# AdaLN block with a test-time-training scan and a routed mixture of experts: PSUM bank assignment, padding rows of the expert scatter, and in-place second layer norm

A Trainium2 kernel in raw Bass, reviewed for correctness before it was run.

## The reference

~~~python
import numpy as np
import jax
import jax.numpy as jnp
def _softmax(x, axis=-1):
    return jax.nn.softmax(x, axis=axis)
def _gelu(x):
    return jax.nn.gelu(x, approximate=True)
def _silu(x):
    return jax.nn.silu(x)
def _sigmoid(x):
    return jax.nn.sigmoid(x)
def _layernorm(x, axis=-1, eps=1e-05):
    m = jnp.mean(x, axis=axis, keepdims=True)
    v = jnp.var(x, axis=axis, keepdims=True)
    return (x - m) / jnp.sqrt(v + eps)
def _scatter_add(tgt, idx, src, axis=0):
    return tgt.at[idx].add(src)
def _segment_sum(src, seg, n):
    return jax.ops.segment_sum(src, seg, n)
kernel_name = 'mk_adaln_d1_jaxref_r8_97f226'
def setup_inputs(seed: int=0):
    np.random.seed(seed)
    _w = jnp.asarray
    def _L0_attn_setup():
        import jax, jax.numpy as jnp
        import numpy as np
        LR = 0.001
        def _mlp(params, h):
            W1, b1, W2, b2 = params
            return jax.nn.silu(h @ W1 + b1) @ W2 + b2
        key = jax.random.key(seed)
        ks = jax.random.split(key, 6)
        B, S, D = (8, 256, 128)
        sc = 1.0 / np.sqrt(D)
        x = jax.random.normal(ks[0], (B, S, D), dtype=jnp.float32)
        W_Q = jax.random.normal(ks[1], (D, D), dtype=jnp.float32) * sc
        W_KV = jax.random.normal(ks[2], (D, 2 * D), dtype=jnp.float32) * sc
        W1 = jax.random.normal(ks[3], (D, D), dtype=jnp.float32) * sc
        b1 = jnp.zeros((D,), dtype=jnp.float32)
        W2 = jax.random.normal(ks[4], (D, D), dtype=jnp.float32) * sc
        b2 = jnp.zeros((D,), dtype=jnp.float32)
        return {'x': x, 'W_Q': W_Q, 'W_KV': W_KV, 'W1': W1, 'b1': b1, 'W2': W2, 'b2': b2}
    _L0_attn_in = _L0_attn_setup()
    def _L0_ffn_setup():
        import jax, jax.numpy as jnp
        import numpy as np
        import math
        D_MODEL, D_FF, N_EXPERTS, TOP_K, N_SHARED = (128, 512, 8, 2, 1)
        B, T = (4, 128)
        SCALE = 1.0 / math.sqrt(N_SHARED + TOP_K / N_EXPERTS)
        key = jax.random.key(seed)
        ks = jax.random.split(key, 10)
        s1 = 1.0 / math.sqrt(D_MODEL)
        s2 = 1.0 / math.sqrt(D_FF)
        return {'x': jax.random.normal(ks[0], (B, T, D_MODEL), dtype=jnp.float32), 'w_router': jax.random.normal(ks[1], (N_EXPERTS, D_MODEL), dtype=jnp.float32) * s1, 'W1': jax.random.normal(ks[2], (N_EXPERTS, D_FF, D_MODEL), dtype=jnp.float32) * s1, 'b1': jax.random.normal(ks[3], (N_EXPERTS, D_FF), dtype=jnp.float32) * 0.02, 'W2': jax.random.normal(ks[4], (N_EXPERTS, D_MODEL, D_FF), dtype=jnp.float32) * s2, 'b2': jax.random.normal(ks[5], (N_EXPERTS, D_MODEL), dtype=jnp.float32) * 0.02, 'Ws1': jax.random.normal(ks[6], (D_FF, D_MODEL), dtype=jnp.float32) * s1, 'bs1': jax.random.normal(ks[7], (D_FF,), dtype=jnp.float32) * 0.02, 'Ws2': jax.random.normal(ks[8], (D_MODEL, D_FF), dtype=jnp.float32) * s2, 'bs2': jax.random.normal(ks[9], (D_MODEL,), dtype=jnp.float32) * 0.02}
    _L0_ffn_in = _L0_ffn_setup()
    _L0_c = _w((lambda *s: np.random.randn(*s).astype(np.float32) * 0.05)(4, 128))
    _L0_wmod = _w((lambda *s: np.random.randn(*s).astype(np.float32) * 0.05)(128, 6 * 128) * 128 ** (-0.5))
    _d = {'L0_attn_x': _L0_attn_in['x'], 'L0_attn_W_Q': _L0_attn_in['W_Q'], 'L0_attn_W_KV': _L0_attn_in['W_KV'], 'L0_attn_W1': _L0_attn_in['W1'], 'L0_attn_b1': _L0_attn_in['b1'], 'L0_attn_W2': _L0_attn_in['W2'], 'L0_attn_b2': _L0_attn_in['b2'], 'L0_ffn_w_router': _L0_ffn_in['w_router'], 'L0_ffn_W1': _L0_ffn_in['W1'], 'L0_ffn_b1': _L0_ffn_in['b1'], 'L0_ffn_W2': _L0_ffn_in['W2'], 'L0_ffn_b2': _L0_ffn_in['b2'], 'L0_ffn_Ws1': _L0_ffn_in['Ws1'], 'L0_ffn_bs1': _L0_ffn_in['bs1'], 'L0_ffn_Ws2': _L0_ffn_in['Ws2'], 'L0_ffn_bs2': _L0_ffn_in['bs2'], 'L0_c': _L0_c, 'L0_wmod': _L0_wmod}
    _x0 = _d['L0_attn_x']
    _d['L0_attn_x'] = jax.random.normal(jax.random.fold_in(jax.random.key(seed), 1), (4, 1024, 128), dtype=_x0.dtype)
    del _x0
    return _d
def reference(L0_attn_x, L0_attn_W_Q, L0_attn_W_KV, L0_attn_W1, L0_attn_b1, L0_attn_W2, L0_attn_b2, L0_ffn_w_router, L0_ffn_W1, L0_ffn_b1, L0_ffn_W2, L0_ffn_b2, L0_ffn_Ws1, L0_ffn_bs1, L0_ffn_Ws2, L0_ffn_bs2, L0_c, L0_wmod):
    def _L0_attn_ref(x, W_Q, W_KV, W1, b1, W2, b2):
        import jax, jax.numpy as jnp
        import numpy as np
        LR = 0.001
        def _mlp(params, h):
            W1, b1, W2, b2 = params
            return jax.nn.silu(h @ W1 + b1) @ W2 + b2
        kv = x @ W_KV
        k, v = jnp.split(kv, 2, axis=-1)
        k = jnp.swapaxes(k, 0, 1)
        v = jnp.swapaxes(v, 0, 1)
        def loss_fn(params, k_t, v_t):
            return jnp.mean((_mlp(params, k_t) - v_t) ** 2)
        def step(params, kvt):
            k_t, v_t = kvt
            g = jax.grad(loss_fn)(params, k_t, v_t)
            new_params = tuple((p - LR * gp for p, gp in zip(params, g)))
            return (new_params, None)
        params, _ = jax.lax.scan(step, (W1, b1, W2, b2), (k, v))
        q = x @ W_Q
        return _mlp(params, q)
    def _L0_ffn_ref(x, w_router, W1, b1, W2, b2, Ws1, bs1, Ws2, bs2):
        import jax, jax.numpy as jnp
        import numpy as np
        import math
        D_MODEL, D_FF, N_EXPERTS, TOP_K, N_SHARED = (128, 512, 8, 2, 1)
        B, T = (4, 128)
        SCALE = 1.0 / math.sqrt(N_SHARED + TOP_K / N_EXPERTS)
        logits = jnp.einsum('btd,ed->bte', x, w_router)
        probs = jax.nn.softmax(logits, axis=-1)
        vals, idx = jax.lax.top_k(probs, TOP_K)
        gates = jnp.sum(jax.nn.one_hot(idx, N_EXPERTS, dtype=x.dtype) * vals[..., None], axis=-2)
        hs = jax.nn.gelu(jnp.einsum('btd,fd->btf', x, Ws1) + bs1)
        acc = jnp.einsum('btf,df->btd', hs, Ws2) + bs2
        h = jax.nn.gelu(jnp.einsum('btd,efd->btef', x, W1) + b1)
        y = jnp.einsum('btef,edf->bted', h, W2) + b2
        acc = acc + jnp.einsum('bted,bte->btd', y, gates)
        return SCALE * acc
    x = L0_attn_x
    mod = (_silu(L0_c) @ L0_wmod).reshape(L0_c.shape[0], 6, 1, -1)
    sa, ca, ga, sb, cb, gb = (mod[:, 0], mod[:, 1], mod[:, 2], mod[:, 3], mod[:, 4], mod[:, 5])
    ga = (2 * (ga >= 0) - 1) * jnp.maximum(jnp.abs(ga), 0.25)
    gb = (2 * (gb >= 0) - 1) * jnp.maximum(jnp.abs(gb), 0.25)
    h = _layernorm(x, axis=-1) * (1 + ca) + sa
    x = x + ga * _L0_attn_ref(h, L0_attn_W_Q, L0_attn_W_KV, L0_attn_W1, L0_attn_b1, L0_attn_W2, L0_attn_b2)
    h = _layernorm(x, axis=-1) * (1 + cb) + sb
    x = x + gb * _L0_ffn_ref(h, L0_ffn_w_router, L0_ffn_W1, L0_ffn_b1, L0_ffn_W2, L0_ffn_b2, L0_ffn_Ws1, L0_ffn_bs1, L0_ffn_Ws2, L0_ffn_bs2)
    return x
_drawn_inputs = setup_inputs
def setup_inputs(seed=0):
    import zlib
    import numpy as np
    out = dict(_drawn_inputs(seed))
    spreads = {'L0_attn_b1': (0.0, 0.558), 'L0_attn_b2': (0.0, 0.332)}
    factors = {'L0_attn_W_KV': 8.0,
     'L0_ffn_b1': 42.401,
     'L0_ffn_b2': 28.111,
     'L0_ffn_bs1': 8.0,
     'L0_ffn_bs2': 8.0}
    for name, (base, spread) in spreads.items():
        noise = np.random.default_rng([zlib.crc32(name.encode()), seed]).standard_normal(out[name].shape)
        drawn = base * np.exp(spread * noise) if base else spread * noise
        out[name] = jnp.asarray(drawn.astype(out[name].dtype))
    for name, factor in factors.items():
        out[name] = (out[name] * factor).astype(out[name].dtype)
    return out
~~~

## The kernel before

This version failed with a data race:

~~~text
PsumBankConflict: PSUM bank conflict (core 0): DVE READ(bank3) and the earlier PE WRITE(bank3) both use PSUM bank 3, partitions 0-31, and nothing orders them: the earlier instruction is PE instruction #8 and engine DVE is only synchronized with PE instructions through #4. Two engines may not access one 2048-byte PSUM bank within the same 32-partition quadrant at the same time, reads included and whether or not their bytes overlap (here partitions 0-127 on PE and 0-127 on DVE): the bank is one single-ported RAM per partition and the hardware does not arbitrate. On trn2 the NEFF runs to completion and NRT reports TRAINIUM_NC_ERROR_TYPE_PSUM_COLLISION (NRT_EXEC_COMPLETED_WITH_ERR, code 1004), a colliding read can return corrupted data and a colliding Activation or DVE write is mostly dropped; measured for every pairing of a PE write, an Activation read or write and a DVE read or write in one block, clean across quadrants and across banks. Order the two with a semaphore wait, or put them on different banks. (neuron-cc's scheduler fences such pairs, in a pass concourse does not run; Tile serializes the accesses to each PSUM bank.)
Prior Instruction I-186 :  PE Matmult out=[dt.float32@bank3_set+256:[[512, 128], [1, 128]]] in=[dt.float32@wmod_set+512:[[768, 128], [1, 128]], dt.float32@scB_set:[[128, 128], [1, 128]]] start_tensor_calc=True stop_tensor_calc=True tile_size=(128, 128) tile_position=(0, 0) 
[cut]
~~~

Parts that the change does not touch are left out, as marked.

~~~python
from contextlib import ExitStack
import concourse.bass as bass
from concourse import mybir
ACT = mybir.ActivationFunctionType
ALU = mybir.AluOpType
F32 = mybir.dt.float32
BF16 = mybir.dt.bfloat16
F32R = mybir.dt.float32r
I32 = mybir.dt.int32
AX_X = mybir.AxisListType.X
P = 128
B, S, D = 4, 1024, 128
STEPS = P // B
CH = S // STEPS
E, F = 8, 512
FT = F // P
GRP = 4
NG = CH // GRP
TOK = GRP * P
LR = 0.001
KAPPA = LR * 2.0 / (B * D)
SCALE = (1 + 2 / E) ** -0.5
EPS = 1e-5
N_H = 3
TOL = 2.0 ** -10
TS = 2 * P
SH = TS
SUB = TS // P
SLAB = 2 * F + FT + D
N_TILES = (2 * B * S) // TS + E - 1
CAP = B * S
N_SH = B * S // SH
XS_ROWS = -(-(E * CAP + (E - 1) * TS) // (8 * P)) * 8 * P
YS_ROWS = 2 * B * S + 2 * P
ROW = D + 4
N_TAB = E + E + E * E + CAP // TS + N_TILES + CH + 8
def program(nc, x, w_q, w_kv, w1, b1, w2, b2, w_router,
            s_w1t, s_b1, s_w2t, s_b2, cond, w_mod, slabs, ident_in, before_in, lower_in, tabs_in, xs, ys, out):
    with ExitStack() as ctx:
        ctx.enter_context(nc.allow_non_contiguous_dma(reason="small transposed operands"))
        def sb(name, shape, dt=F32):
            return ctx.enter_context(nc.sbuf_tensor(name, shape, dt))
        scan_sems, spent = ExitStack(), []
        def sem(name):
            return ctx.enter_context(nc.semaphore(name))
        def scan_sem(name):
            spent.append(scan_sems.enter_context(nc.semaphore(name)))
            return spent[-1]
        bank = [ctx.enter_context(nc.psum_tensor(f"bank{i}", [P, 512], F32)) for i in range(8)]
        bankb = [t[:, :].bitcast(BF16) for t in bank]
# ... lines 51 to 102 left out
        def phase(stack):
            return lambda name, shape, dt=F32: stack.enter_context(nc.sbuf_tensor(name, shape, dt))
# ... lines 105 to 174 left out
        with ExitStack() as stack, block() as blk:
# ... lines 176 to 204 left out
            def _(act):
                for dst, src in ((condT[:, :], cond.rearrange("b d -> d b")), (wmod[:, :], w_mod),
# ... lines 207 to 209 left out
                                 (b2c[:, :], b2.rearrange("(d o) -> d o", o=1))):
                    act.dma_start(dst, src).then_inc(s_small, 16)
                act.wait_ge(s_small, 160)
                nc.scalar.activation(scT[:, :], condT[:, :], ACT.Silu).then_inc(sc_ready, 1)
# ... lines 214 to 220 left out
            def _(pe):
                pe.wait_ge(sc_ready, 2)
                for i, n in enumerate((0, 1, 3, 4)):
                    mm = pe.matmul(bank[3][:, i * B:(i + 1) * B], wmod[:, n * D:(n + 1) * D], scT[:, :], start=True, stop=True)
                mm.then_inc(mod_ready, 1)
                lhs = scB[:, :, :].rearrange("p b t -> p (b t)")
                for i, n in enumerate((2, 5)):
                    pe.matmul(bank[2][:, i * D:(i + 1) * D], lhs, wmod[:, n * D:(n + 1) * D], start=True, stop=True)
                for i, n in enumerate((3, 4)):
                    pe.matmul(bank[3][:, (i + 1) * D:(i + 2) * D], lhs, wmod[:, n * D:(n + 1) * D], start=True, stop=True)
                pe.transpose(bank[2][:, 2 * P:3 * P], W2[:, :], ident[:, :])
                pe.transpose(bank[2][:, 3 * P:4 * P], wq[:, :], ident[:, :]).then_inc(mod_ready, 1)
                pe.sem_inc(ln1.tr, 2)
                with pe.Fori(0, NG // 2) as pair:
                    for k in range(2):
                        ln1.transpose(pe, pair * 2, k)
            @blk.vector
            def _(dve):
                for half in range(2):
                    dve.wait_ge(s_x[half], 16 * B)
                    with dve.Fori(half * NG // 2, (half + 1) * NG // 2) as g:
                        for j in range(GRP):
                            c = g * GRP + j
                            dve.bn_stats(stats[:, c, :], xr[:, c, :]).then_inc(bn_ready, 1)
                dve.wait_ge(bn_ready, CH)
                ln1.vector_stats(dve)
# ... lines 247 to 249 left out
                for n in (1, 3):
                    dve.tensor_scalar(modT[:, n, :], modT[:, n, :], 1.0, None, ALU.add).then_inc(modT_ready, 1)
                ln1.vector(dve)
                dve.tensor_copy(identb[:, :], ident[:, :])
                dve.wait_ge(s_b, 16 * 5)
                dve.tensor_copy(lowerb[:, :], mkh[:, :]).then_inc(set_ready, 1)
                dve.wait_ge(set_ready, 2)
                dve.tensor_scalar(mk[:, :], before[:, :], -KAPPA, None, ALU.mult)
                dve.tensor_scalar(mkh[:, :], before[:, :], -KAPPA / 2, None, ALU.mult)
                dve.tensor_scalar(b1h[:, :], b1c[:, :], 0.5, None, ALU.mult)
                dve.wait_ge(mod_ready, 2)
                dve.tensor_copy(gate[:, :, :].rearrange("p m d -> p (m d)"), bank[2][:, 0:2 * D]).then_inc(gate_done, 1)
                dve.tensor_copy(sbrow[:, :], bank[3][:, D:2 * D])
                dve.tensor_scalar(cbrow[:, :], bank[3][:, 2 * D:3 * D], 1.0, None, ALU.add)
                dve.tensor_copy(W2T[:, :], bank[2][:, 2 * P:3 * P])
                dve.tensor_copy(wqT[:, :], bank[2][:, 3 * P:4 * P])
                dve.wait_ge(gate_done, 1)
                dve.tensor_scalar(gtm[:, 0, :, :], gate[:, :, :], 0.0, 2.0, ALU.is_ge, ALU.mult).then_inc(gate_done, 1)
                dve.scalar_tensor_tensor(out=gtm[:, 1, :, :], in0=gate[:, :, :], scalar=-1.0, in1=gate[:, :, :],
                                         op0=ALU.mult, op1=ALU.max).then_inc(gate_done, 1)
                dve.wait_ge(gate_done, 3)
                dve.tensor_scalar(gtm[:, 1, :, :], gtm[:, 1, :, :], 0.25, None, ALU.max).then_inc(gate_done, 1)
                dve.wait_ge(gate_done, 4)
                dve.scalar_tensor_tensor(out=gate[:, :, :], in0=gtm[:, 0, :, :], scalar=-1.0,
                                         in1=gtm[:, 1, :, :], op0=ALU.add, op1=ALU.mult).then_inc(gate_done, 1)
                dve.wait_ge(gate_done, 5)
                dve.tensor_scalar(gate[:, 1, :], gate[:, 1, :], SCALE, None, ALU.mult)
                for m, (hi, lo) in enumerate(((w1H, w1L), (w2H, w2L))):
                    dve.wait_ge(w_hi, m + 1)
# ... lines 279 to 281 left out
        RING = 4
        kv = [psb(f"kv{i}", [P, 2 * P]) for i in range(RING)]
        krow = [psb(f"krow{i}", [P, P]) for i in range(RING)]
        G = [psb(f"G{i}", [P, P]) for i in range(RING)]
# ... lines 286 to 298 left out
        HZ, HY, HF, HG, LA, LB, LC, LD = (bank[i] for i in range(8))
        LAb, LBb = bankb[4], bankb[5]
        with block() as blk:
# ... lines 302 to 315 left out
            def _(sp):
                sp.wait_ge(fill_ready, 1)
                for i in range(XS_ROWS // (8 * P)):
                    sp.dma_start(xs[i * 8 * P:(i + 1) * 8 * P, :].rearrange("(p q) w -> p (q w)", q=8),
                                 fill[:, :, :].rearrange("p q w -> p (q w)")).then_inc(s_fill, 16)
                sp.wait_ge(s_fill, 16 * (XS_ROWS // (8 * P)))
            @blk.tensor
            def _(pe):
                def mm(dst, lhs, rhs, start, stop):
                    return pe.matmul(dst, lhs, rhs, start=start, stop=stop, skip_group_check=True)
                def q_proj(q):
# ... lines 327 to 633 left out
            def _(dve):
                def stt(dst, a, s, b, o0, o1):
                    return dve.scalar_tensor_tensor(out=dst, in0=a, scalar=s, in1=b, op0=o0, op1=o1)
                def q_G_(q, r):
# ... lines 638 to 706 left out
                def h_new2(c):
                    dve.wait_ge(h_U2, c + 1)
                    for w, u in ((W2[:, :], HG[:, 0:P]), (W2T[:, :], HG[:, P:2 * P]), (b2c[:, :], HG[:, 2 * P:2 * P + 1])):
                        stt(w, u, -KAPPA, w, ALU.mult, ALU.add).then_inc(h_W2, 1)
                dve.tensor_copy(W1L[:, :], W1[:, :]).then_inc(l_W1, 1)
                for dst, src in ((b1L, b1c), (b1hL, b1h)):
                    dve.tensor_copy(dst[:, :], src[:, :]).then_inc(l_b1, 1)
                for dst, src in ((W2L, W2), (W2TL, W2T), (b2L, b2c)):
                    dve.tensor_copy(dst[:, :], src[:, :]).then_inc(l_W2, 1)
                dve.tensor_copy(fill[:, :, D], cut["dump"]).then_inc(fill_ready, 1)
                dve.sem_inc(h_W1, 1)
                dve.sem_inc(h_b1, 2)
                dve.sem_inc(h_W2, 3)
                q_G_(0, 0)
                q_G_(1, 1)
                for j in range(2):
                    l_Ga(0, j)
                    l_e1(0, 0, j)
                    l_u_(0, j)
# ... lines 726 to 828 left out
        with block() as blk:
# ... lines 830 to 841 left out
            def _(sp):
                with sp.If(holding(sp) < 4 * P):
                    for dst, src in ((W1[:, :], w1), (W2[:, :], w2), (b1c[:, :], b1.rearrange("(d o) -> d o", o=1)),
                                     (b2c[:, :], b2.rearrange("(d o) -> d o", o=1))):
                        sp.dma_start(dst, src).then_inc(s_again, 16)
            @blk.tensor
            def _(pe):
# ... lines 849 to 884 left out
            def _(dve):
                with dve.If(holding(dve) < 4 * P):
                    dve.wait_ge(w2t_again, 1)
                    dve.tensor_copy(W2T[:, :], bank[0][:, 0:P]).then_inc(w2t_copied, 1)
                    dve.tensor_scalar(b1h[:, :], b1c[:, :], 0.5, None, ALU.mult).then_inc(w2t_copied, 1)
                    dve.wait_ge(w2t_copied, 2)
                    dve.sem_inc(w_step, 6)
# ... lines 892 to 919 left out
        with ExitStack() as stack, block() as blk:
# ... lines 921 to 975 left out
            def _(dve):
                dve.tensor_scalar(diag[:, :], ident[:, :], b2c[:, 0:1], None, ALU.mult).then_inc(d_ready, 1)
                dve.sem_inc(o_used, 2)
                dve.wait_ge(b_ready, 1)
# ... lines 980 to 1001 left out
            def _(pool):
                pool.sem_inc(x1_ready, 2)
                pool.wait_ge(gab_ready, 1)
                with pool.Fori(0, NG) as g:
                    xs = xr[:, bass.ts(g, GRP), :]
                    pool.tensor_tensor(xs, xs, gab[:, :].unsqueeze(1).broadcast_to([P, GRP, D]), ALU.add).then_inc(xg_ready, 1)
                pool.wait_ge(xg_ready, NG)
                with pool.Fori(0, NG // 2) as pair:
                    for k in range(2):
                        g = pair * 2 + k
                        pool.wait_ge(o_used, g + 3)
                        xs = xr[:, bass.ts(g, GRP), :]
                        pool.tensor_tensor(xs, t1[k][:, :, :], xs, ALU.add).then_inc(x1_ready, 1)
        scan_sems.close()
        tail = ExitStack()
        hrow = phase(tail)("hrow", [P, CH, ROW])
        with ExitStack() as stack, block() as blk:
            psb = phase(stack)
            hst = [psb(f"hst{i}", [P, GRP, D]) for i in range(2)]
            lg, zs, eq, wide, sel1, sel2 = (psb(n, [P, CH, E]) for n in ("lg", "zs", "eq", "wide", "sel1", "sel2"))
            selb = psb("selb", [P, CH, E], BF16)
            top1, top2, rk1, rk2, gap, rsum, slotf = (psb(n, [P, CH]) for n in "top1 top2 rk1 rk2 gap rsum slotf".split())
            cnt, need, last = (psb(n, [P, E]) for n in ("cnt", "need", "last"))
            over = psb("over", [P, E, CAP // TS])
            tri = psb("tri", [P, E, E])
            past = psb("past", [P, N_TILES, E])
            first, rowf = psb("first", [P, N_TILES]), psb("rowf", [P, N_TILES])
            ln2 = LayerNorm("ln2", 2)
# ... lines 1030 to 1072 left out
                act.wait_ge(step, 9)
                nc.scalar.activation(gap[:, :], gap[:, :], ACT.Exp).then_inc(ex_ready, 1)
            @blk.vector
            def _(dve):
                ln2.vector_stats(dve)
                ln2.refine(dve)
                def centre(g):
                    for j in range(GRP):
                        c = g * GRP + j
                        dve.scalar_tensor_tensor(out=hst[g % 2][:, j, :], in0=xr[:, c, :], scalar=mean[:, c:c + 1], in1=cbrow[:, :],
                                                 op0=ALU.subtract, op1=ALU.mult).then_inc(centred, 1)
                def place(g):
                    dve.wait_ge(centred, (g + 1) * GRP)
                    for j in range(GRP):
                        c = g * GRP + j
                        dve.scalar_tensor_tensor(out=hrow[:, c, 0:D], in0=hst[g % 2][:, j, :], scalar=rstd[:, c:c + 1], in1=sbrow[:, :],
                                                 op0=ALU.mult, op1=ALU.add).then_inc(placed, 1)
                centre(0)
                for g in range(NG):
                    if g + 1 < NG:
                        centre(g + 1)
                    place(g)
                n = [0]
                def link(ins):
                    ins.then_inc(step, 1)
                    n[0] += 1
                    dve.wait_ge(step, n[0])
                bc = lambda t: t[:, :].unsqueeze(2).broadcast_to([P, CH, E])
                row = lambda name: cut[name].unsqueeze(1).broadcast_to([P, CH, E])
                dve.wait_ge(lg_copied, 1)
                link(dve.tensor_reduce(top1[:, :], lg[:, :, :], AX_X, ALU.max))
# ... lines 1104 to 1133 left out
                link(dve.tensor_tensor(over[:, :, :], cnt[:, :].unsqueeze(2).broadcast_to([P, E, CAP // TS]),
                                       cut["step"].unsqueeze(1).broadcast_to([P, E, CAP // TS]), ALU.is_gt))
                link(dve.tensor_reduce(need[:, :], over[:, :, :], AX_X, ALU.add))
                link(dve.tensor_tensor(tri[:, :, :], need[:, :].unsqueeze(1).broadcast_to([P, E, E]),
                                       cut["tri"].rearrange("p (a b) -> p a b", b=E), ALU.mult))
                link(dve.tensor_reduce(last[:, :], tri[:, :, :], AX_X, ALU.add))
                link(dve.tensor_tensor(past[:, :, :], cut["tile"].unsqueeze(2).broadcast_to([P, N_TILES, E]),
                                       last[:, :].unsqueeze(1).broadcast_to([P, N_TILES, E]), ALU.is_ge))
                link(dve.tensor_reduce(etab[:, :], past[:, :, :], AX_X, ALU.add))
                link(dve.tensor_tensor(past[:, :, :], past[:, :, :], need[:, :].unsqueeze(1).broadcast_to([P, N_TILES, E]), ALU.mult))
                link(dve.tensor_reduce(first[:, :], past[:, :, :], AX_X, ALU.add))
                link(dve.tensor_tensor(rowf[:, :], cut["tile"], first[:, :], ALU.subtract))
                link(dve.tensor_scalar(rowf[:, :], rowf[:, :], float(TS), None, ALU.mult))
                link(dve.scalar_tensor_tensor(out=rowf[:, :], in0=etab[:, :], scalar=float(CAP), in1=rowf[:, :],
                                              op0=ALU.mult, op1=ALU.add))
                dve.tensor_copy(row_i[:, :], rowf[:, :])
                dve.tensor_scalar(e_i[:, :], etab[:, :], float(E - 1), None, ALU.min)
        RX = 4
        HALF = FT // 2
        with block() as blk:
            psb = phase(tail)
            hgH, hgL = ([psb(f"{n}{i}", [P, SH], F32R) for i in range(2)] for n in ("hgH", "hgL"))
            hx = [psb(f"hx{i}", [P, HALF, SH]) for i in range(2)]
            hhH, hhL = ([psb(f"{n}{i}", [P, FT, SH], F32R) for i in range(2)] for n in ("hhH", "hhL"))
            yT = [psb(f"yT{i}", [P, SH]) for i in range(2)]
            ysh = psb("ysh", [P, SUB, D])
            xt = [psb(f"xt{i}", [P, SUB, ROW]) for i in range(RX)]
            slab = [psb(f"slab{i}", [P, SLAB]) for i in range(3)]
            hg = [psb(f"hg{i}", [P, TS]) for i in range(2)]
            hid = [psb(f"hid{i}", [P, FT, TS]) for i in range(2)]
            yb = [psb(f"yb{i}", [P, SUB, D]) for i in range(2)]
            yo = [psb(f"yo{i}", [P, SUB, D]) for i in range(RX)]
            other = psb("other", [P, SUB])
            gt = [psb(f"gt{i}", [P, SUB]) for i in range(RX)]
            dst = [psb(f"dst{i}", [P, SUB], I32) for i in range(RX)]
            yg = [psb(f"yg{i}", [P, GRP, 2 * D]) for i in range(RX)]
            s_disp = sem("s_disp")
            s_xt, s_sc, s_yg = ([sem(f"{n}{i}") for i in range(RX)] for n in ("s_xt", "s_sc", "s_yg"))
            s_slab = [sem(f"s_slab{i}") for i in range(3)]
            hgH_ready, hgL_ready = sem("hgH_ready"), sem("hgL_ready")
            u_ready, x_ready, hi_ready, h_ready = sem("up_ready"), sem("gelu_ready"), sem("hi_ready"), sem("hid_ready")
            y_ready, yt_ready, ty_ready, post_ready = sem("down_ready"), sem("yt_ready"), sem("ty_ready"), sem("post_ready")
            sh_ready, meta_step, meta_ready = sem("sh_ready"), sem("meta_step"), sem("meta_ready")
            sum_ready, scaled_ready, fin_ready, s_out = sem("sum_ready"), sem("scaled_ready"), sem("fin_ready"), sem("s_out")
            e_tx, e_hg, e_u, e_x, e_y, e_yb, e_yo = (sem(f"e_{n}") for n in "tx hg u x y yb yo".split())
            TX, TY = 6, 7
            out_v = [out[b].rearrange("(c t) d -> t c d", t=STEPS) for b in range(B)]
            ys_v = ys[0:2 * B * S, :].rearrange("(c p k) d -> p c (k d)", p=P, k=2)
            def store(sp, g):
                sp.wait_ge(fin_ready, g + 1)
                for b in range(B):
                    sp.dma_start(out_v[b][:, g * GRP:(g + 1) * GRP, :],
                                 xr[b * STEPS:(b + 1) * STEPS, g * GRP:(g + 1) * GRP, :]).then_inc(s_out, 16)
            def u_half(t, n):
                return bank[2 * (t % 2) + n // HALF][:, (n % HALF) * SH:(n % HALF + 1) * SH]
            def turned_half(t):
                return bank[TY][:, (t % 2) * SH:(t % 2 + 1) * SH]
            def e_half(j, n):
                return bank[2 * (j % 2) + n // HALF][:, (n % HALF) * TS:(n % HALF + 1) * TS]
            def fed(j):
                return bank[TX][:, (j % 2) * TS:(j % 2 + 1) * TS]
            @blk.sync
            def _(sp):
                def weights(j):
                    if j >= 3:
                        sp.wait_ge(e_yb, j - 2)
                    e = sp.value_load(e_i[0:1, j:j + 1], min_val=0, max_val=E - 1)
                    sp.dma_start(slab[j % 3][:, :], slabs[:, bass.ds(e, 1), :].rearrange("p o w -> p (o w)")).then_inc(s_slab[j % 3], 16)
                for j in range(3):
                    weights(j)
                sp.wait_ge(s_disp, 16 * 2 * CH)
                for j in range(N_TILES):
                    if j >= RX:
                        sp.wait_ge(e_tx, j - RX + 1)
                        sp.wait_ge(meta_ready, j - RX + 1)
                    row = sp.value_load(row_i[0:1, j:j + 1], min_val=0, max_val=XS_ROWS - TS)
                    sp.dma_start(xt[j % RX][:, :, :], xs[bass.ds(row, TS), :].rearrange("(s p) w -> p s w", p=P)).then_inc(s_xt[j % RX], 16)
                    if j >= RX:
                        weights(j - 1)
                weights(N_TILES - 1)
                for r in range(RX):
                    sp.wait_ge(s_sc[r], 16 * SUB * len(range(r, N_TILES, RX)))
                for g in range(NG):
                    if g >= RX:
                        sp.wait_ge(fin_ready, g - RX + 1)
                    sp.dma_start(yg[g % RX][:, :, :], ys_v[:, g * GRP:(g + 1) * GRP, :]).then_inc(s_yg[g % RX], 16)
                    if g >= RX - 1:
                        store(sp, g - RX + 1)
# ... lines 1222 to 1225 left out
            def _(pe):
                def up(t):
                    pe.wait_ge(hgL_ready, t + 1)
                    if t >= 2:
                        pe.wait_ge(x_ready, FT * (t - 1))
                    for n in range(FT):
                        for m, (w, h) in enumerate(((w1H, hgH), (w1H, hgL), (w1L, hgH))):
# ... lines 1233 to 1235 left out
                def down(t):
                    if t >= 2:
                        pe.wait_ge(yt_ready, t - 1)
                    for n in range(FT):
                        pe.wait_ge(h_ready, 2 * t + n // HALF + 1)
                        for m, (w, h) in enumerate(((w2H, hhH), (w2H, hhL), (w2L, hhH))):
                            mm = pe.matmul(bank[4 + t % 2][:, 0:SH], w[:, n, :], h[t % 2][:, n, :],
                                           start=(n == 0 and m == 0), stop=(n == FT - 1 and m == 2))
                    mm.then_inc(y_ready, 1)
                def turn(t):
                    pe.wait_ge(yt_ready, t + 1)
                    if t >= 2:
                        pe.wait_ge(post_ready, t - 1)
                    for s in range(SUB):
                        tr = pe.transpose(turned_half(t)[:, s * P:(s + 1) * P], yT[t % 2][:, s * P:(s + 1) * P], ident[:, :])
                    tr.then_inc(ty_ready, 1)
                def feed(j):
                    pe.wait_ge(s_xt[j % RX], 16 * (j // RX + 1))
                    if j >= 2:
                        pe.wait_ge(e_hg, j - 1)
                    for s in range(SUB):
                        tr = pe.transpose(fed(j)[:, s * P:(s + 1) * P], xt[j % RX][:, s, 0:D], ident[:, :])
                    tr.then_inc(e_tx, 1)
                def e_up(j):
                    pe.wait_ge(s_slab[j % 3], 16 * (j // 3 + 1))
                    pe.wait_ge(e_hg, j + 1)
                    if j >= 2:
                        pe.wait_ge(e_x, FT * (j - 1))
                    for n in range(FT):
                        pe.matmul(e_half(j, n), slab[j % 3][:, n * P:(n + 1) * P], hg[j % 2][:, :],
                                  start=True, stop=True).then_inc(e_u, 1)
                def e_down(j):
                    if j >= 2:
                        pe.wait_ge(e_yb, j - 1)
                    for s in range(SUB):
                        for n in range(FT):
                            if s == 0:
                                pe.wait_ge(e_x, FT * j + n + 1)
                            mm = pe.matmul(bank[4 + j % 2][:, s * D:(s + 1) * D], hid[j % 2][:, n, s * P:(s + 1) * P],
                                           slab[j % 3][:, F + n * P:F + (n + 1) * P], start=(n == 0), stop=(n == FT - 1))
                    mm.then_inc(e_y, 1)
                up(0)
                for t in range(N_SH):
                    if t + 1 < N_SH:
                        up(t + 1)
                    if t:
                        turn(t - 1)
                    down(t)
                turn(N_SH - 1)
                pe.wait_ge(x_ready, FT * N_SH)
                feed(0)
                feed(1)
                e_up(0)
                for j in range(N_TILES):
                    if j + 2 < N_TILES:
                        feed(j + 2)
                    if j + 1 < N_TILES:
                        e_up(j + 1)
                    e_down(j)
            @blk.scalar
            def _(act):
                def high(t):
                    if t >= 2:
                        act.wait_ge(u_ready, 2 * (t - 1))
                    src = hT[:, t * SUB:(t + 1) * SUB, :].rearrange("p c t -> p (c t)")
                    nc.scalar.copy(hgH[t % 2][:, :], src).then_inc(hgH_ready, 1)
                def gelu(t):
                    for n in range(FT):
                        a = n // HALF
                        act.wait_ge(u_ready, 2 * t + a + 1)
                        if t:
                            act.wait_ge(h_ready, 2 * (t - 1) + a + 1)
                        nc.scalar.activation(hx[a][:, n % HALF, :], u_half(t, n),
                                             ACT.Gelu_apprx_tanh, bias=sb1[:, n:n + 1]).then_inc(x_ready, 1)
                def evacuate(t):
                    act.wait_ge(y_ready, t + 1)
                    if t >= 2:
                        act.wait_ge(ty_ready, t - 1)
                    nc.scalar.activation(yT[t % 2][:, :], bank[4 + t % 2][:, 0:SH], ACT.Identity,
                                         bias=bs2T[:, 0:1]).then_inc(yt_ready, 1)
                def e_gelu(j):
                    if j >= 2:
                        act.wait_ge(e_y, j - 1)
                    for n in range(FT):
                        act.wait_ge(e_u, FT * j + n + 1)
                        nc.scalar.activation(hid[j % 2][:, n, :], e_half(j, n), ACT.Gelu_apprx_tanh,
                                             bias=slab[j % 3][:, 2 * F + n:2 * F + n + 1]).then_inc(e_x, 1)
                nc.scalar.preload_act_table_set("gelu_apprx_tanh_and_others")
                high(0)
                high(1)
                gelu(0)
                for t in range(N_SH):
                    if t + 2 < N_SH:
                        high(t + 2)
                    if t + 1 < N_SH:
                        gelu(t + 1)
                    evacuate(t)
# ... lines 1333 to 1335 left out
            def _(dve):
# ... lines 1337 to 1342 left out
                def split(t):
                    if t >= 2:
                        dve.wait_ge(y_ready, t - 1)
                    for a in range(2):
                        dve.wait_ge(x_ready, FT * t + (a + 1) * HALF)
                        hi, lo = (h[t % 2][:, a * HALF:(a + 1) * HALF, :] for h in (hhH, hhL))
                        dve.tensor_copy(hi, hx[a][:, :, :]).then_inc(hi_ready, 1)
                        dve.wait_ge(hi_ready, 2 * t + a + 1)
                        dve.tensor_tensor(lo, hx[a][:, :, :], hi.bitcast(F32), ALU.subtract).then_inc(h_ready, 1)
                def post(t):
                    dve.wait_ge(ty_ready, t + 1)
                    dve.tensor_tensor(ysh[:, :, :], turned_half(t).rearrange("p (s d) -> p s d", s=SUB),
                                      gate[:, 1, :].unsqueeze(1).broadcast_to([P, SUB, D]), ALU.mult).then_inc(post_ready, 1)
                    dve.wait_ge(post_ready, t + 1)
                    xc = xr[:, t * SUB:(t + 1) * SUB, :]
                    dve.tensor_tensor(xc, ysh[:, :, :], xc, ALU.add).then_inc(sh_ready, 1)
                    dve.wait_ge(sh_ready, t + 1)
                def e_high(j):
                    dve.wait_ge(e_tx, j + 1)
                    if j >= 2:
                        dve.wait_ge(e_u, FT * (j - 1))
                    dve.tensor_copy(hg[j % 2][:, :], fed(j)).then_inc(e_hg, 1)
                def meta(j):
                    r = j % RX
                    if j >= RX:
                        dve.wait_ge(s_sc[r], 16 * SUB * (j // RX))
                    dve.tensor_scalar(other[:, :], xt[r][:, :, D + 1], etab[:, j:j + 1], None, ALU.not_equal).then_inc(meta_step, 1)
                    dve.wait_ge(meta_step, 2 * j + 1)
                    dve.tensor_tensor(dst[r][:, :], xt[r][:, :, D], other[:, :], ALU.add)
                    dve.tensor_tensor(gt[r][:, :], xt[r][:, :, D + 3], other[:, :], ALU.mult).then_inc(meta_step, 1)
                    dve.wait_ge(meta_step, 2 * j + 2)
                    dve.tensor_tensor(gt[r][:, :], xt[r][:, :, D + 2], gt[r][:, :], ALU.add).then_inc(meta_ready, 1)
                def e_post(j):
                    r = j % RX
                    dve.wait_ge(e_y, j + 1)
                    dve.tensor_tensor(yb[j % 2][:, :, :], bank[4 + j % 2][:, 0:SUB * D].rearrange("p (s d) -> p s d", s=SUB),
                                      slab[j % 3][:, 2 * F + FT:SLAB].unsqueeze(1).broadcast_to([P, SUB, D]), ALU.add).then_inc(e_yb, 1)
                    dve.wait_ge(e_yb, j + 1)
                    dve.wait_ge(meta_ready, j + 1)
                    for s in range(SUB):
                        dve.tensor_scalar(yo[r][:, s, :], yb[j % 2][:, s, :], gt[r][:, s:s + 1], None, ALU.mult).then_inc(e_yo, 1)
                low(0)
                low(1)
                split(0)
                for t in range(N_SH):
                    if t + 2 < N_SH:
                        low(t + 2)
                    if t + 1 < N_SH:
                        split(t + 1)
                    if t:
# ... lines 1393 to 1402 left out
                for g in range(NG):
                    r = g % RX
                    dve.wait_ge(s_yg[r], 16 * (g // RX + 1))
                    dve.tensor_tensor(yg[r][:, :, 0:D], yg[r][:, :, 0:D], yg[r][:, :, D:2 * D], ALU.add).then_inc(sum_ready, 1)
                    dve.wait_ge(sum_ready, g + 1)
                    dve.tensor_tensor(yg[r][:, :, 0:D], yg[r][:, :, 0:D], gate[:, 1, :].unsqueeze(1).broadcast_to([P, GRP, D]),
                                      ALU.mult).then_inc(scaled_ready, 1)
            @blk.gpsimd
            def _(pool):
                pool.wait_ge(s_fill, 16 * (XS_ROWS // (8 * P)))
                for c in range(CH):
                    for k in range(2):
                        pool.indirect_dma_start(out=xs[:, :], out_offset=bass.IndirectOffsetOnAxis(ap=slot_i[:, c, k:k + 1], axis=0),
                                                in_=hrow[:, c, :], in_offset=None).then_inc(s_disp, 16)
                def scatter(j):
                    r = j % RX
                    pool.wait_ge(meta_ready, j + 1)
                    for s in range(SUB):
                        pool.wait_ge(e_yo, SUB * j + s + 1)
                        pool.indirect_dma_start(out=ys[:, :], out_offset=bass.IndirectOffsetOnAxis(ap=dst[r][:, s:s + 1], axis=0),
                                                in_=yo[r][:, s, :], in_offset=None).then_inc(s_sc[r], 16)
                for j in range(N_TILES):
                    scatter(j)
                pool.wait_ge(sh_ready, N_SH)
                for g in range(NG):
                    pool.wait_ge(scaled_ready, g + 1)
                    xc = xr[:, g * GRP:(g + 1) * GRP, :]
                    pool.tensor_tensor(xc, yg[g % RX][:, :, 0:D], xc, ALU.add).then_inc(fin_ready, 1)
        tail.close()
_INS = ['L0_attn_x', 'L0_attn_W_Q', 'L0_attn_W_KV', 'L0_attn_W1', 'L0_attn_b1', 'L0_attn_W2', 'L0_attn_b2',
        'L0_ffn_w_router', 'L0_ffn_W1', 'L0_ffn_b1', 'L0_ffn_W2', 'L0_ffn_b2', 'L0_ffn_Ws1', 'L0_ffn_bs1',
        'L0_ffn_Ws2', 'L0_ffn_bs2', 'L0_c', 'L0_wmod']
def kernel(**inputs):
# ... lines 1436 to 1440 left out
    arrays, args = {}, []
    step = _np.arange(P) % STEPS
    given = {name: _np.ascontiguousarray(inputs[name]) for name in _INS}
    ew1, eb1, ew2, eb2 = (given.pop(f"L0_ffn_{n}") for n in ("W1", "b1", "W2", "b2"))
    given["slabs"] = _np.ascontiguousarray(_np.concatenate([
        ew1.transpose(2, 0, 1), ew2.reshape(E, D, FT, P).transpose(3, 0, 2, 1).reshape(P, E, F),
        eb1.reshape(E, FT, P).transpose(2, 0, 1), _np.broadcast_to(eb2, (P, E, D))], axis=2))
    given["L0_ffn_Ws1"] = _np.ascontiguousarray(given["L0_ffn_Ws1"].reshape(FT, P, D).transpose(2, 0, 1))
    given["L0_ffn_Ws2"] = _np.ascontiguousarray(given["L0_ffn_Ws2"].reshape(D, FT, P).transpose(2, 1, 0))
    given["ident"] = _np.eye(P, dtype=_np.float32)
    given["before"] = (step[:, None] < step[None, :]).astype(_np.float32)
    given["lower"] = (_np.arange(P)[:, None] < _np.arange(P)[None, :]).astype(_np.float32)
    experts = _np.arange(E)
    given["tabs"] = _np.concatenate([
        _np.broadcast_to(_np.concatenate([experts, E - experts, (experts[:, None] >= experts[None, :]).reshape(-1),
                                          TS * _np.arange(CAP // TS), _np.arange(N_TILES)]), (P, N_TAB - CH - 8)),
        2 * (_np.arange(CH)[None, :] * P + _np.arange(P)[:, None]),
        2 * B * S + (_np.arange(P)[:, None] * 8 + _np.arange(8)[None, :]) % P], axis=1).astype(_np.float32)
    for name, a in given.items():
        arrays[f"in_{name}_dram"] = a
        args.append(nc.dram_tensor(f"in_{name}_dram", a.shape, _mybir.dt.from_np(a.dtype), kind="ExternalInput").ap())
    out = nc.dram_tensor("out_0_dram", (B, S, D), F32, kind="ExternalOutput").ap()
    xs = nc.dram_tensor("xs", (XS_ROWS, ROW), F32, kind="Internal").ap()
    ys = nc.dram_tensor("ys", (YS_ROWS, D), F32, kind="Internal").ap()
    program(nc, *args, xs, ys, out)
    r = _run(nc, [arrays], core_ids=[0])
    return r.results[0]["out_0_dram"]
~~~

## The change

The change reassigns PSUM banks. The broadcast shift and scale rows move to bank 4, the transposes alternate between banks 6 and 7, and the expert up-projection signals once per full bank. Padding rows now carry a large sentinel that is clamped by `min` to a dump row private to each ring slot, so scatters in flight never share a DRAM row. The second layer norm works in place in `hrow`, and the expert metadata is computed with two fused operations.

~~~diff
--- before.py
+++ after.py
@@ -30,9 +30,10 @@
 N_TILES = (2 * B * S) // TS + E - 1
 CAP = B * S
 N_SH = B * S // SH
 XS_ROWS = -(-(E * CAP + (E - 1) * TS) // (8 * P)) * 8 * P
-YS_ROWS = 2 * B * S + 2 * P
+RX = 4
+YS_ROWS = 2 * B * S + RX * TS
 ROW = D + 4
 N_TAB = E + E + E * E + CAP // TS + N_TILES + CH + 8
 def program(nc, x, w_q, w_kv, w1, b1, w2, b2, w_router,
             s_w1t, s_b1, s_w2t, s_b2, cond, w_mod, slabs, ident_in, before_in, lower_in, tabs_in, xs, ys, out):
@@ -226,9 +227,9 @@
                 lhs = scB[:, :, :].rearrange("p b t -> p (b t)")
                 for i, n in enumerate((2, 5)):
                     pe.matmul(bank[2][:, i * D:(i + 1) * D], lhs, wmod[:, n * D:(n + 1) * D], start=True, stop=True)
                 for i, n in enumerate((3, 4)):
-                    pe.matmul(bank[3][:, (i + 1) * D:(i + 2) * D], lhs, wmod[:, n * D:(n + 1) * D], start=True, stop=True)
+                    pe.matmul(bank[4][:, i * D:(i + 1) * D], lhs, wmod[:, n * D:(n + 1) * D], start=True, stop=True)
                 pe.transpose(bank[2][:, 2 * P:3 * P], W2[:, :], ident[:, :])
                 pe.transpose(bank[2][:, 3 * P:4 * P], wq[:, :], ident[:, :]).then_inc(mod_ready, 1)
                 pe.sem_inc(ln1.tr, 2)
                 with pe.Fori(0, NG // 2) as pair:
@@ -258,10 +259,10 @@
                 dve.tensor_scalar(mkh[:, :], before[:, :], -KAPPA / 2, None, ALU.mult)
                 dve.tensor_scalar(b1h[:, :], b1c[:, :], 0.5, None, ALU.mult)
                 dve.wait_ge(mod_ready, 2)
                 dve.tensor_copy(gate[:, :, :].rearrange("p m d -> p (m d)"), bank[2][:, 0:2 * D]).then_inc(gate_done, 1)
-                dve.tensor_copy(sbrow[:, :], bank[3][:, D:2 * D])
-                dve.tensor_scalar(cbrow[:, :], bank[3][:, 2 * D:3 * D], 1.0, None, ALU.add)
+                dve.tensor_copy(sbrow[:, :], bank[4][:, 0:D])
+                dve.tensor_scalar(cbrow[:, :], bank[4][:, D:2 * D], 1.0, None, ALU.add)
                 dve.tensor_copy(W2T[:, :], bank[2][:, 2 * P:3 * P])
                 dve.tensor_copy(wqT[:, :], bank[2][:, 3 * P:4 * P])
                 dve.wait_ge(gate_done, 1)
                 dve.tensor_scalar(gtm[:, 0, :, :], gate[:, :, :], 0.0, 2.0, ALU.is_ge, ALU.mult).then_inc(gate_done, 1)
@@ -712,9 +713,9 @@
                 for dst, src in ((b1L, b1c), (b1hL, b1h)):
                     dve.tensor_copy(dst[:, :], src[:, :]).then_inc(l_b1, 1)
                 for dst, src in ((W2L, W2), (W2TL, W2T), (b2L, b2c)):
                     dve.tensor_copy(dst[:, :], src[:, :]).then_inc(l_W2, 1)
-                dve.tensor_copy(fill[:, :, D], cut["dump"]).then_inc(fill_ready, 1)
+                dve.memset(fill[:, :, D], 1e6).then_inc(fill_ready, 1)
                 dve.sem_inc(h_W1, 1)
                 dve.sem_inc(h_b1, 2)
                 dve.sem_inc(h_W2, 3)
                 q_G_(0, 0)
@@ -1016,9 +1017,8 @@
         tail = ExitStack()
         hrow = phase(tail)("hrow", [P, CH, ROW])
         with ExitStack() as stack, block() as blk:
             psb = phase(stack)
-            hst = [psb(f"hst{i}", [P, GRP, D]) for i in range(2)]
             lg, zs, eq, wide, sel1, sel2 = (psb(n, [P, CH, E]) for n in ("lg", "zs", "eq", "wide", "sel1", "sel2"))
             selb = psb("selb", [P, CH, E], BF16)
             top1, top2, rk1, rk2, gap, rsum, slotf = (psb(n, [P, CH]) for n in "top1 top2 rk1 rk2 gap rsum slotf".split())
             cnt, need, last = (psb(n, [P, E]) for n in ("cnt", "need", "last"))
@@ -1078,15 +1078,15 @@
                 ln2.refine(dve)
                 def centre(g):
                     for j in range(GRP):
                         c = g * GRP + j
-                        dve.scalar_tensor_tensor(out=hst[g % 2][:, j, :], in0=xr[:, c, :], scalar=mean[:, c:c + 1], in1=cbrow[:, :],
+                        dve.scalar_tensor_tensor(out=hrow[:, c, 0:D], in0=xr[:, c, :], scalar=mean[:, c:c + 1], in1=cbrow[:, :],
                                                  op0=ALU.subtract, op1=ALU.mult).then_inc(centred, 1)
                 def place(g):
                     dve.wait_ge(centred, (g + 1) * GRP)
                     for j in range(GRP):
                         c = g * GRP + j
-                        dve.scalar_tensor_tensor(out=hrow[:, c, 0:D], in0=hst[g % 2][:, j, :], scalar=rstd[:, c:c + 1], in1=sbrow[:, :],
+                        dve.scalar_tensor_tensor(out=hrow[:, c, 0:D], in0=hrow[:, c, 0:D], scalar=rstd[:, c:c + 1], in1=sbrow[:, :],
                                                  op0=ALU.mult, op1=ALU.add).then_inc(placed, 1)
                 centre(0)
                 for g in range(NG):
                     if g + 1 < NG:
@@ -1147,9 +1147,8 @@
                 link(dve.scalar_tensor_tensor(out=rowf[:, :], in0=etab[:, :], scalar=float(CAP), in1=rowf[:, :],
                                               op0=ALU.mult, op1=ALU.add))
                 dve.tensor_copy(row_i[:, :], rowf[:, :])
                 dve.tensor_scalar(e_i[:, :], etab[:, :], float(E - 1), None, ALU.min)
-        RX = 4
         HALF = FT // 2
         with block() as blk:
             psb = phase(tail)
             hgH, hgL = ([psb(f"{n}{i}", [P, SH], F32R) for i in range(2)] for n in ("hgH", "hgL"))
@@ -1162,9 +1161,9 @@
             hg = [psb(f"hg{i}", [P, TS]) for i in range(2)]
             hid = [psb(f"hid{i}", [P, FT, TS]) for i in range(2)]
             yb = [psb(f"yb{i}", [P, SUB, D]) for i in range(2)]
             yo = [psb(f"yo{i}", [P, SUB, D]) for i in range(RX)]
-            other = psb("other", [P, SUB])
+            row2 = psb("row2", [P, SUB])
             gt = [psb(f"gt{i}", [P, SUB]) for i in range(RX)]
             dst = [psb(f"dst{i}", [P, SUB], I32) for i in range(RX)]
             yg = [psb(f"yg{i}", [P, GRP, 2 * D]) for i in range(RX)]
             s_disp = sem("s_disp")
@@ -1175,9 +1174,8 @@
             y_ready, yt_ready, ty_ready, post_ready = sem("down_ready"), sem("yt_ready"), sem("ty_ready"), sem("post_ready")
             sh_ready, meta_step, meta_ready = sem("sh_ready"), sem("meta_step"), sem("meta_ready")
             sum_ready, scaled_ready, fin_ready, s_out = sem("sum_ready"), sem("scaled_ready"), sem("fin_ready"), sem("s_out")
             e_tx, e_hg, e_u, e_x, e_y, e_yb, e_yo = (sem(f"e_{n}") for n in "tx hg u x y yb yo".split())
-            TX, TY = 6, 7
             out_v = [out[b].rearrange("(c t) d -> t c d", t=STEPS) for b in range(B)]
             ys_v = ys[0:2 * B * S, :].rearrange("(c p k) d -> p c (k d)", p=P, k=2)
             def store(sp, g):
                 sp.wait_ge(fin_ready, g + 1)
@@ -1186,13 +1184,13 @@
                                  xr[b * STEPS:(b + 1) * STEPS, g * GRP:(g + 1) * GRP, :]).then_inc(s_out, 16)
             def u_half(t, n):
                 return bank[2 * (t % 2) + n // HALF][:, (n % HALF) * SH:(n % HALF + 1) * SH]
             def turned_half(t):
-                return bank[TY][:, (t % 2) * SH:(t % 2 + 1) * SH]
+                return bank[6 + t % 2][:, 0:SH]
             def e_half(j, n):
                 return bank[2 * (j % 2) + n // HALF][:, (n % HALF) * TS:(n % HALF + 1) * TS]
             def fed(j):
-                return bank[TX][:, (j % 2) * TS:(j % 2 + 1) * TS]
+                return bank[6 + j % 2][:, 0:TS]
             @blk.sync
             def _(sp):
                 def weights(j):
                     if j >= 3:
@@ -1261,10 +1259,11 @@
                     pe.wait_ge(e_hg, j + 1)
                     if j >= 2:
                         pe.wait_ge(e_x, FT * (j - 1))
                     for n in range(FT):
-                        pe.matmul(e_half(j, n), slab[j % 3][:, n * P:(n + 1) * P], hg[j % 2][:, :],
-                                  start=True, stop=True).then_inc(e_u, 1)
+                        mm = pe.matmul(e_half(j, n), slab[j % 3][:, n * P:(n + 1) * P], hg[j % 2][:, :], start=True, stop=True)
+                        if n % HALF == HALF - 1:
+                            mm.then_inc(e_u, 1)
                 def e_down(j):
                     if j >= 2:
                         pe.wait_ge(e_yb, j - 1)
                     for s in range(SUB):
@@ -1282,8 +1281,9 @@
                         turn(t - 1)
                     down(t)
                 turn(N_SH - 1)
                 pe.wait_ge(x_ready, FT * N_SH)
+                pe.wait_ge(post_ready, N_SH)
                 feed(0)
                 feed(1)
                 e_up(0)
                 for j in range(N_TILES):
@@ -1316,9 +1316,9 @@
                 def e_gelu(j):
                     if j >= 2:
                         act.wait_ge(e_y, j - 1)
                     for n in range(FT):
-                        act.wait_ge(e_u, FT * j + n + 1)
+                        act.wait_ge(e_u, 2 * j + n // HALF + 1)
                         nc.scalar.activation(hid[j % 2][:, n, :], e_half(j, n), ACT.Gelu_apprx_tanh,
                                              bias=slab[j % 3][:, 2 * F + n:2 * F + n + 1]).then_inc(e_x, 1)
                 nc.scalar.preload_act_table_set("gelu_apprx_tanh_and_others")
                 high(0)
@@ -1359,20 +1359,23 @@
                     dve.wait_ge(sh_ready, t + 1)
                 def e_high(j):
                     dve.wait_ge(e_tx, j + 1)
                     if j >= 2:
-                        dve.wait_ge(e_u, FT * (j - 1))
+                        dve.wait_ge(e_u, 2 * (j - 1))
                     dve.tensor_copy(hg[j % 2][:, :], fed(j)).then_inc(e_hg, 1)
                 def meta(j):
                     r = j % RX
                     if j >= RX:
                         dve.wait_ge(s_sc[r], 16 * SUB * (j // RX))
-                    dve.tensor_scalar(other[:, :], xt[r][:, :, D + 1], etab[:, j:j + 1], None, ALU.not_equal).then_inc(meta_step, 1)
-                    dve.wait_ge(meta_step, 2 * j + 1)
-                    dve.tensor_tensor(dst[r][:, :], xt[r][:, :, D], other[:, :], ALU.add)
-                    dve.tensor_tensor(gt[r][:, :], xt[r][:, :, D + 3], other[:, :], ALU.mult).then_inc(meta_step, 1)
-                    dve.wait_ge(meta_step, 2 * j + 2)
+                    e = etab[:, j:j + 1]
+                    dve.scalar_tensor_tensor(out=row2[:, :], in0=xt[r][:, :, D + 1], scalar=e, in1=xt[r][:, :, D],
+                                             op0=ALU.not_equal, op1=ALU.add)
+                    dve.scalar_tensor_tensor(out=gt[r][:, :], in0=xt[r][:, :, D + 1], scalar=e, in1=xt[r][:, :, D + 3],
+                                             op0=ALU.not_equal, op1=ALU.mult).then_inc(meta_step, 1)
+                    dve.wait_ge(meta_step, j + 1)
+                    dve.tensor_tensor(dst[r][:, :], row2[:, :], cut["dump"][:, SUB * r:SUB * (r + 1)], ALU.min)
                     dve.tensor_tensor(gt[r][:, :], xt[r][:, :, D + 2], gt[r][:, :], ALU.add).then_inc(meta_ready, 1)
+                    dve.wait_ge(meta_ready, j + 1)
                 def e_post(j):
                     r = j % RX
                     dve.wait_ge(e_y, j + 1)
                     dve.tensor_tensor(yb[j % 2][:, :, :], bank[4 + j % 2][:, 0:SUB * D].rearrange("p (s d) -> p s d", s=SUB),
@@ -1408,9 +1411,8 @@
                     dve.tensor_tensor(yg[r][:, :, 0:D], yg[r][:, :, 0:D], gate[:, 1, :].unsqueeze(1).broadcast_to([P, GRP, D]),
                                       ALU.mult).then_inc(scaled_ready, 1)
             @blk.gpsimd
             def _(pool):
-                pool.wait_ge(s_fill, 16 * (XS_ROWS // (8 * P)))
                 for c in range(CH):
                     for k in range(2):
                         pool.indirect_dma_start(out=xs[:, :], out_offset=bass.IndirectOffsetOnAxis(ap=slot_i[:, c, k:k + 1], axis=0),
                                                 in_=hrow[:, c, :], in_offset=None).then_inc(s_disp, 16)
@@ -1454,9 +1456,9 @@
     given["tabs"] = _np.concatenate([
         _np.broadcast_to(_np.concatenate([experts, E - experts, (experts[:, None] >= experts[None, :]).reshape(-1),
                                           TS * _np.arange(CAP // TS), _np.arange(N_TILES)]), (P, N_TAB - CH - 8)),
         2 * (_np.arange(CH)[None, :] * P + _np.arange(P)[:, None]),
-        2 * B * S + (_np.arange(P)[:, None] * 8 + _np.arange(8)[None, :]) % P], axis=1).astype(_np.float32)
+        2 * B * S + _np.arange(P)[:, None] + P * _np.arange(8)[None, :]], axis=1).astype(_np.float32)
     for name, a in given.items():
         arrays[f"in_{name}_dram"] = a
         args.append(nc.dram_tensor(f"in_{name}_dram", a.shape, _mybir.dt.from_np(a.dtype), kind="ExternalInput").ap())
     out = nc.dram_tensor("out_0_dram", (B, S, D), F32, kind="ExternalOutput").ap()
~~~

## The check

The check is the build for the chip, then a run in the instruction-level simulator with its race detector on. The run must end, and the outputs must be finite and agree with the reference within bounds. The ways it can end:

A. it passes
B. a data race: two accesses to the same memory (SBUF, PSUM or DRAM) that nothing orders, a PSUM bank conflict among them
C. a semaphore race: a wait that different increments can meet, or an increment or clear that is not ordered with a wait and can change what the wait sees
D. deadlock or hang: instructions wait on each other for ever, whether the build finds the cycle, the simulator stops, or the run times out
E. NaN or inf turns up in an output or on the way
F. wrong values: finite, but they differ from the reference by more than the check allows
G. a read of memory that was never written or still holds another tile's data, or an access out of bounds
H. the build refuses the kernel: no space, an operand or instruction that the hardware rules do not allow, or a check of the builder such as low-precision accumulation
I. the chip stops the program with an error

## The review, before the run

**Setup banks.** The reported conflict was PE writing `bank[3][:, (i + 1) * D:...]` while DVE read the first four modulation results there. The row matmuls now write `bank[4]`. DVE reads it after `dve.wait_ge(mod_ready, 2)`, whose second increment is on the last PE transpose, after all bank 2 and bank 4 writes. Bank 3 has no PE write after `mod_ready` 1. The banks of `ln1.transpose` are not shown; earlier use of 2 and 3 beside it suggests 0 and 1.

**Banks 6 and 7.** The Trainium skill's PSUM page makes bank × quadrant the unit of collision, so two halves of one bank were unsafe.
- `turned_half(t)` is now `bank[6 + t % 2]`. `turn(t)` waits `post_ready >= t - 1`, so `post(t-2)` has read that bank.
- `fed(j)` uses the same pair. `feed(j)` waits `e_hg >= j - 1`, so `e_high(j-2)` has read.
- At the hand-over, `pe.wait_ge(post_ready, N_SH)` covers both banks before `feed(0)`. `turn(15)` precedes this wait, so `post(15)` can run. A cycle would need `e_high(0)` ahead of `post(15)` in the DVE lines left out.

**Banks 0 to 3.** `HALF` is 2 and `FT` is 4, so `e_up` increments `e_u` twice per tile, after each bank is full. `e_gelu` waits `2*j + n//HALF + 1`, so ACT reads a bank only after PE has left it. `e_high` waits `2*(j-1)`, exactly the end of `e_up(j-2)`, which frees `hg[j % 2]`. Reuse of the bank pair is held by `e_x >= FT*(j-1)`. The move from the shared expert is held by `x_ready >= FT*N_SH`.

**Banks 4 and 5.** `turn(15)` has seen `yt_ready` 16, so ACT is finished before `e_down(0)`. Later tiles wait `e_yb`. The two accumulation groups in the bank run one after the other.

**Metadata.** `meta_step` rises once per tile and is awaited at `j + 1`.
- `row2` is written before the instruction carrying that increment, on the in-order Vector queue, so `min` sees it.
- The new `dve.wait_ge(meta_ready, j + 1)` protects the single `row2` from the next trip.
- `dst[r]`, `gt[r]` and `yo[r]` are reused only after `s_sc[r] >= 32*(j//4)`. Only that slot's completed scatters can supply this count.
- SP reloads `xt` after both `e_tx` and `meta_ready`.

**Dump rows.** Real rows are at most 8191, so `min` leaves them alone. Padding gives 1e6 or 1e6+1, both exact in fp32, and becomes 8192 + p + 128*(2r+s). The largest is 9215 and `YS_ROWS` is 9216. Rows are distinct over p, s and the four slots, so unordered scatters no longer meet. Padding gates are zero and their activations finite. `cut["dump"]` must still be allocated in the last block; its use in earlier blocks suggests a whole-kernel tensor.

**Dropped `s_fill` wait.** SP still waits for all 34 fills in the scan block. Pool issues later, past block boundaries that `hrow` and `slot_i` already depend on.

**In-place norm.** `place(g)` waits `centred >= (g+1)*GRP`; `centre(0)` and `centre(g+1)` supply that count. Input and output patterns are identical, and `placed` still publishes the final value.

**Expert ring.** `weights(j)` waits `e_yb >= j - 2`, so the slab user three tiles back is done. Feeding two tiles ahead closes no cycle with SP's loads: load j+2 needs only `meta(j-2)` and, through `weights(j)`, `e_post(j-3)`.

**Build and numerics.** The routing block's SBUF need falls with `hst` gone, and `RX` is now global. The arithmetic of the gates and the norm is unchanged.

**Least trusted.** The previous run stopped in setup, so it says nothing about the expert phase. The place deserving least trust is bank 4 against the unseen `ln1` transposes, then the unseen DVE order around `post(N_SH - 1)`. Each visible suspicion closes on a quoted wait.

Chances: A 0.59, B 0.16, C 0.03, D 0.06, E 0.02, F 0.07, G 0.03, H 0.03, I 0.01.

Forecast: A

## The result

The version passed the check. It also gave the right result on a Trainium2 chip.

## Why

**Setup.** The earlier run decides this place. Its message names a write to `bank3_set+256` from `wmod_set+512`, which is the trip `i = 1`, `n = 4` of the row loop. Counting four modulation matmuls, two gate matmuls and two row matmuls makes it the eighth, matching "PE instruction #8". DVE was synchronized only "through #4", the matmul that raises `mod_ready` to 1.

The row matmuls now write `bank[4][:, i * D:(i + 1) * D]`, and DVE reads them after `dve.wait_ge(mod_ready, 2)`. That increment sits on the `wq` transpose, issued after both of them. Moving only the DVE slices and leaving the matmuls on bank 3 would have kept the conflict and read the wrong bank.

**Banks 6 and 7.** The two buffers of `turned_half` and of `fed` are now separate banks. With halves of one bank, `feed(1)` could write while `e_high(0)` read the other half, since neither of the first two feeds waits on `e_hg`.

Sharing the pair creates a new hand-over. Before `turn(15)`, PE has waited only for `post_ready >= 14`, so `post(14)` on bank 6 and `post(15)` on bank 7 may still be reading. `pe.wait_ge(post_ready, N_SH)` with `N_SH` = 16 covers both. Without it, `feed(0)` and `feed(1)` would have had no wait in the printed code to order them against those reads.

**Expert up-projection.** `HALF` is 2, so `if n % HALF == HALF - 1` gives two increments per tile, each when a bank is full. ACT waits `2 * j + n // HALF + 1`, and DVE waits `2 * (j - 1)` before reusing `hg`. Leaving the old `FT * (j - 1)` in `e_high` would have asked for twice the count that ends `e_up(j - 2)`: at j = 2 it needs 4, all of `e_up(1)`, and at j = 3 it needs 8, all of `e_up(3)`, which itself waits for `e_hg` 4. That would have stopped.

**Dump rows.** The old table, `(p * 8 + k) % P`, repeats every 16 partitions, so 1024 entries shared 128 rows. Any 128 consecutive fill rows of `xs` still held distinct entries, so the sharing was between scatters, not inside one. The Trainium skill's DMA page asks for unique indices within one scatter and for a semaphore wait between transfers that must be ordered.

The new entry is 8192 + p + 128k, with k = `SUB * r + s`. It is distinct for every partition, subtile and ring slot, and its maximum of 9215 fits `YS_ROWS` = 9216. A later tile in the same slot waits on `s_sc[r]`. Real rows reach 2·4095 + 1 = 8191, so `ALU.min` leaves them unchanged. What dump rows hold does not reach the output, because `ys_v` reads only `ys[0:2 * B * S, :]`.

**Metadata.** `row2` carries no increment, but the next instruction on the same in-order engine does, and `dve.wait_ge(meta_step, j + 1)` follows it. `dve.wait_ge(meta_ready, j + 1)` keeps the next trip from overwriting `row2` early.

**In-place norm.** `place(g)` waits for `(g + 1) * GRP` increments of `centred`, and reads and writes the same elements of `hrow`. A smaller wait would have left that read of `hrow` unordered with the write by `centre`.

**Not settled.** Pool's wait on `s_fill` is gone. SP still waits for all 34 fills, and the clean run shows that order reaches Pool, but the code of the block boundary is not printed. No run with a single one of these changes removed is shown, so each slip above is not run. The earlier run ended at its first conflict and says nothing about the expert phase.

## On a chip

By the Trainium skill's PSUM page, colliding reads near the edge of an overlap window can return wrong data even without the error being raised, so unordered bank accesses could spoil a chip run. This version also gave the right result on a Trainium2 chip, so nothing is open for that run. Other inputs rest on the quoted waits in the code, not on a run shown.

## The review in hindsight

The forecast was right. The steps that decided it were the bank-by-bank pass and especially the hand-over: "`pe.wait_ge(post_ready, N_SH)` covers both banks before `feed(0)`", where merging the transposes and feeds onto one pair of banks could have brought a new conflict. The counts of `e_u` against both of its waits, and the dump-row maximum of 9215 against 9216, were also worked with real numbers.

One step rests on something not shown: "Padding gates are zero and their activations finite." The printed fill code sets only column `D` of the fill rows, so a zero gate was assumed. A zero gate was also not needed for the output values: `ys_v` stops at row `2 * B * S`, so no dump row is summed into the output. That line would have closed the question of the gate directly. Finite activations are a separate matter, since a NaN on the way also fails the check.

The review marked its doubts about the `ln1` transposes and the DVE order around `post(N_SH - 1)` as unseen, which was fair. The clean run settles both.

## What to carry to other kernels

When double buffers move from halves of a PSUM bank to whole banks, check three things: that the signal is raised only after the last write to the bank, that every waiter uses the new count, and that a stage inheriting the banks waits for the last reader of the stage before. When scattered padding rows go to a dump area, give every partition, subtile and slot in flight its own row, check that a slot is reused only after its scatters have completed, and check the largest index against the allocation. A run that stops at its first conflict says nothing about the phases behind it, so trace those afresh.
